# A change to a kernel

A Trainium2 kernel in raw Bass. Each change is traced through the code before it is run; then its result is given, and at the end why.

## The inputs

From the reference program:

~~~python
kernel_name = 'mk_adj_resnorm_d2_adj_r2_41788c'
_drawn_inputs = setup_inputs
def setup_inputs(seed: int=0):
    np.random.seed(seed)
    _w = jnp.asarray
    def _rec_inputs():
        import jax
        import jax.numpy as jnp
        _gk = jax.random.key(seed)
        x = -0.0002928 + 1 * jax.random.normal(jax.random.fold_in(_gk, 1), (2048, 256), jnp.float32)
        _a = jax.random.bernoulli(jax.random.fold_in(_gk, 2), 0.00195312, (2048, 2048))
        _a = jnp.logical_or(_a, jnp.swapaxes(_a, -1, -2))
        _a = jnp.logical_or(_a, jnp.eye(2048, dtype=bool))
        _af = _a.astype(jnp.float32)
        _af = _af * jax.random.uniform(jax.random.fold_in(_gk, 3), (2048, 2048), jnp.float32, 0.05, 5.41998)
        adj = _af
        return (x, adj)
    x, adj = _rec_inputs()
    def _L0_gnn_setup():
        import jax, jax.numpy as jnp
        import numpy as np
        N = 4096
        D = 256
        EPS = 1e-12
        key = jax.random.key(seed)
        k1, k2 = jax.random.split(key)
        cur = jax.random.normal(k1, (N, D), dtype=jnp.float32)
        incidence_m = jax.random.normal(k2, (N, N), dtype=jnp.float32)
        return {'cur': cur, 'incidence_m': incidence_m}
    _L0_gnn_all = _L0_gnn_setup()
    _L0_gnn_in = {k: v for k, v in _L0_gnn_all.items() if k in ()}
    del _L0_gnn_all
    def _L1_gnn_setup():
        import jax, jax.numpy as jnp
        import numpy as np
        N = 4096
        D = 256
        key = jax.random.key(seed)
        ks = jax.random.split(key, 6)
        s = 1.0 / np.sqrt(D)
        return {'x': jax.random.normal(ks[0], (N, D), jnp.float32), 'spatial_encoding': jax.random.normal(ks[1], (N, N), jnp.float32), 'edge_encoding': jax.random.normal(ks[2], (N, N), jnp.float32), 'Wq': jax.random.normal(ks[3], (D, D), jnp.float32) * s, 'bq': jnp.zeros((D,), jnp.float32), 'Wk': jax.random.normal(ks[4], (D, D), jnp.float32) * s, 'bk': jnp.zeros((D,), jnp.float32), 'Wv': jax.random.normal(ks[5], (D, D), jnp.float32) * s, 'bv': jnp.zeros((D,), jnp.float32)}
    _L1_gnn_all = _L1_gnn_setup()
    _L1_gnn_in = {k: v for k, v in _L1_gnn_all.items() if k in ('Wq', 'bq', 'Wk', 'bk', 'Wv', 'bv')}
    del _L1_gnn_all
    return {'x': x, 'adj': adj, 'L1_gnn_Wq': _L1_gnn_in['Wq'], 'L1_gnn_bq': _L1_gnn_in['bq'], 'L1_gnn_Wk': _L1_gnn_in['Wk'], 'L1_gnn_bk': _L1_gnn_in['bk'], 'L1_gnn_Wv': _L1_gnn_in['Wv'], 'L1_gnn_bv': _L1_gnn_in['bv']}
def setup_inputs(seed=0):
    import zlib
    import numpy as np
    out = dict(_drawn_inputs(seed))
    spreads = {'L1_gnn_bq': (0.0, 0.332), 'L1_gnn_bk': (0.0, 0.8), 'L1_gnn_bv': (0.0, 0.1)}
    factors = {}
    for name, (base, spread) in spreads.items():
        noise = np.random.default_rng([zlib.crc32(name.encode()), seed]).standard_normal(out[name].shape)
        drawn = base * np.exp(spread * noise) if base else spread * noise
        out[name] = jnp.asarray(drawn.astype(out[name].dtype))
    for name, factor in factors.items():
        out[name] = (out[name] * factor).astype(out[name].dtype)
    return out
~~~

## The kernel

This version passes the check below. Parts that the changes do not touch are left out, as marked.

~~~python
from contextlib import ExitStack
import numpy as np
import concourse.bass as bass
from concourse import mybir
F32 = mybir.dt.float32
F16 = mybir.dt.float16
BF16 = mybir.dt.bfloat16
ALU = mybir.AluOpType
ACT = mybir.ActivationFunctionType
AX = mybir.AxisListType
P = 128
LANES = 4
BANK = LANES * P
# ... lines 14 to 19 left out
def gnn_layers(nc, x, adj, wq, wk, wv_t, bq, bk, bv, out):
    N, D = x.shape
    NT = N // P
    KD = D // P
    NG = N // BANK
    HALF = N // 2
    RING = 4
# ... lines 27 to 29 left out
    with ExitStack() as ctx:
        def sb(name, shape, dt=F32):
            return ctx.enter_context(nc.sbuf_tensor(name, shape, dt))
        def ps(name, shape, dt=F32):
            return ctx.enter_context(nc.psum_tensor(name, shape, dt))
        def sem(name):
            return ctx.enter_context(nc.semaphore(name))
        ident = sb("ident", [P, P])
        ones = sb("ones", [P, P])
        minus_half = sb("minus_half", [P, 1])
        xs = sb("xs", [P, NT, D])
        x_split = sb("x_split", [P, NT, 2 * D], F16)
        wq_s = sb("wq_s", [P, KD, D])
        wk_s = sb("wk_s", [P, KD, D])
        wv_s = sb("wv_s", [P, KD, D])
        bq_s = sb("bq_s", [P, KD])
        bk_s = sb("bk_s", [P, KD])
        bv_s = sb("bv_s", [P, D])
        bq_wide = sb("bq_wide", [P, KD, P])
        g_hi = sb("g_hi", [P, KD, D], F16)
        g_lo = sb("g_lo", [P, KD, D], F16)
        y_bias = sb("y_bias", [P, KD])
        wv_u = sb("wv_u", [P, KD, D + 2])
        wv_hi = sb("wv_hi", [P, KD, D + 2], F16)
        wv_lo = sb("wv_lo", [P, KD, D + 2], F16)
        c_bias = sb("c_bias", [P, 1])
        adj_s = sb("adj_s", [P, RING, N])
        score = adj_s[:, RING - 2, :]
# ... lines 58 to 68 stand in the diff
        deg_parts = sb("deg_parts", [P, 2])
        deg_r = sb("deg_r", [P, NT])
        z = sb("z", [P, D])
# ... lines 72 to 75 left out
        x1_t = [sb(f"x1_t{i}", [P, D]) for i in range(2)]
        xt_hi = sb("xt_hi", [P, KD, N], F16)
        xt_lo = sb("xt_lo", [P, KD, N], F16)
        v_split = sb("v_split", [P, NT, 2 * D], F16)
        c_row = sb("c_row", [P, NT])
        y_t = sb("y_t", [P, KD, N])
        yt_hi = [sb(f"yt_hi{i}", [P, KD, P], F16) for i in range(2)]
        yt_lo = [sb(f"yt_lo{i}", [P, KD, P], F16) for i in range(2)]
        chunk_max = sb("chunk_max", [P, NG])
# ... lines 85 to 87 left out
        den = sb("den", [P, 1])
        den_r = sb("den_r", [P, NT])
# ... lines 90 to 100 stand in the diff
        w_loaded = sem("w_loaded")
        const_ready = sem("const_ready")
        ident_ready = sem("ident_ready")
        x_hi_done = sem("x_hi_done")
        x_split_done = sem("x_split_done")
# ... lines 106 to 108 left out
        g_split_done = sem("g_split_done")
# ... lines 110 to 112 left out
        sign_done = sem("sign_done")
        mask0_done = sem("mask0_done")
        count_done = sem("count_done")
        head_floor = sem("head_floor")
# ... lines 117 to 130 stand in the diff
        z_done = sem("z_done")
        stats_done = sem("stats_done")
# ... lines 133 to 139 left out
        xt_lo_done = sem("xt_lo_done")
# ... lines 141 to 144 left out
        y_kept = sem("y_kept")
        y_hi_done = sem("y_hi_done")
        y_lo_done = sem("y_lo_done")
        qk_done = sem("qk_done")
# ... lines 149 to 152 left out
        exp_done = sem("exp_done")
        den_r_done = sem("den_r_done")
        out_ready = sem("out_ready")
        out_stored = [sem(f"out_stored{i}") for i in range(2)]
        adj_rows = adj.rearrange("(t p) n -> t p n", p=P)
        out_rows = out.rearrange("(t p) d -> t p d", p=P)
        x_rows = x.rearrange("(t p) d -> p t d", p=P)
        XT = NT // NG
        def dma_count(n, b):
            return (n + 2 - b) * 8
        def wait_apart(eng, settled, *awaited):
            for reg, _, value in awaited:
                eng.reg_mov(reg, value)
            eng.wait_ge(settled, 1)
            for reg, semaphore, _ in awaited:
                eng.wait_ge(semaphore, reg)
# ... lines 169 to 176 stand in the diff
                if not isinstance(n, int) or n >= 2:
                    sp.wait_ge(adj_loaded[b], dma_count(n - 2, b))
                sp.dma_start(adj_s[:, bass.ds(n % RING, 1), :], adj_rows[n, :, :]).then_inc(adj_loaded[b], 16)
            def load_adj2(t, b, first=False):
                if first:
                    sp.wait_ge(inc_done, NT - RING + t + 1)
# ... lines 183 to 194 stand in the diff
            sp.dma_start(adj_s[:, 0, 0:HALF], adj_rows[0, :, 0:HALF]).then_inc(adj_half_loaded, 16)
            sp.dma_start(adj_s[:, 0, HALF:N], adj_rows[0, :, HALF:N]).then_inc(adj_loaded[0], 16)
# ... lines 197 to 233 stand in the diff
            pool_value = pool.alloc_register("pool_value")
            nc.gpsimd.memset(minus_half[:, :], -0.5).then_inc(const_ready, 1)
            nc.gpsimd.memset(ones[:, :], 1.0).then_inc(const_ready, 1)
            nc.gpsimd.memset(ident[:, :], 0.0).then_inc(const_ready, 1)
            pool.wait_ge(const_ready, 3)
            nc.gpsimd.affine_select(out=ident[:, :], in_=ident[:, :], compare_op=ALU.not_equal, fill=1.0,
                                    base=0, pattern=[[-1, P]], channel_multiplier=1).then_inc(ident_ready, 1)
            def head_norm(n, b):
                wait_apart(pool, const_ready, (pool_value, count_done, n + 1))
                nc.gpsimd.tensor_scalar(head_r[:, b:b + 1], count[:, b:b + 1], HEAD_EPS ** 2, None,
                                        ALU.max).then_inc(head_floor, 1)
                pool.wait_ge(head_floor, n + 1)
                nc.gpsimd.tensor_tensor(head_r[:, b:b + 1], head_r[:, b:b + 1], minus_half[:, :],
                                        ALU.pow).then_inc(head_done, 1)
# ... lines 248 to 250 left out
                                        ALU.pow).then_inc(rstd_done, 1)
            def keep_x1(t, b):
# ... lines 253 to 267 stand in the diff
            with pool.Fori(0, NT) as t:
                row_rstd(t + NT)
        @block.tensor
        def _(pe):
            def weights():
                pe.wait_ge(w_loaded, 16 * 6)
                pe.wait_ge(bq_wide_done, KD)
                for m in range(KD):
                    for k in range(KD):
                        nc.tensor.matmul(ps_w[:, m * D:(m + 1) * D], wq_s[:, k, m * P:(m + 1) * P],
                                         wk_s[:, k, :], start=(k == 0), stop=(k == KD - 1))
                for m in range(KD):
                    for k in range(KD):
                        nc.tensor.matmul(ps_b[:, m:m + 1], wk_s[:, k, m * P:(m + 1) * P], bq_s[:, k:k + 1],
                                         start=(k == 0), stop=(k == KD - 1))
                for m in range(KD):
                    for k in range(KD):
                        nc.tensor.matmul(ps_b[:, KD + m:KD + m + 1], wq_s[:, k, m * P:(m + 1) * P],
                                         bk_s[:, k:k + 1], start=(k == 0), stop=(k == KD - 1))
                for k in range(KD):
# ... lines 288 to 313 stand in the diff
                                               ident[:, :])
                last.then_inc(xt_done, 1)
            def v_y_product(t, first=False):
                pe.wait_ge(xt_lo_done, t + 1)
                if not first:
                    pe.wait_ge(v_lo_done, t)
                xh = [xt_hi[:, k, bass.ts(t, P)] for k in range(KD)]
                xl = [xt_lo[:, k, bass.ts(t, P)] for k in range(KD)]
                for k in range(KD):
                    for a, (left, right) in enumerate(((xh, wv_hi), (xh, wv_lo), (xl, wv_hi))):
# ... lines 324 to 331 stand in the diff
                        for a, (left, right) in enumerate(((g_hi, xh), (g_hi, xl), (g_lo, xh))):
# ... lines 333 to 362 stand in the diff
                if not first:
                    pe.wait_ge(score_done, t * NG + (c + 1 - NG))
                cs = slice(c * BANK, (c + 1) * BANK)
                for k in range(KD):
                    for a, (left, right) in enumerate(((yt_hi[b], xt_hi), (yt_hi[b], xt_lo), (yt_lo[b], xt_hi))):
# ... lines 368 to 393 stand in the diff
                ts = slice(g * XT, (g + 1) * XT)
                act.dma_start(xs[:, ts, :], x_rows[:, ts, :]).then_inc(x_loaded[g], 16)
# ... lines 396 to 398 left out
            for name, src in ((wq_s, wq), (wk_s, wk), (wv_s, wv_t)):
                act.dma_start(name[:, :, :], src.rearrange("(k p) d -> p k d", p=P)).then_inc(w_loaded, 16)
            def sign_tile(n, b):
                act.wait_ge(adj_loaded[b], dma_count(n, b))
                if not isinstance(n, int) or n >= 2:
                    act.wait_ge(count_done, n)
                nc.scalar.activation(sign[:, :], adj_s[:, bass.ds(n % RING, 1), :], ACT.Sign).then_inc(sign_done, 1)
            def mask_tile(n, b):
                act.wait_ge(inc_done, n)
# ... lines 408 to 417 stand in the diff
                                     ps_xt[:, 0:KD * P].rearrange("p (k n) -> p k n", k=KD),
                                     ACT.Copy, scale=X_SCALE).then_inc(xt_hi_done, 1)
            def v_y_tile(t):
                act.wait_ge(v_done, t + 1)
                nc.scalar.activation(c_row[:, bass.ds(t, 1)], ps_v[:, D:D + 1], ACT.Identity,
                                     scale=2 * DEG_SCALE / (X_SCALE * W_SCALE), bias=c_bias[:, :])
                nc.scalar.activation(v_split[:, bass.ds(t, 1), 0:D], ps_v[:, 0:D], ACT.Copy,
                                     scale=1.0 / (X_SCALE * W_SCALE)).then_inc(v_hi_done, 1)
                act.wait_ge(y_done, t + 1)
                for m in range(KD):
# ... lines 428 to 463 stand in the diff
                                     scale=W_SCALE).then_inc(g_hi_done, 1)
# ... lines 465 to 526 stand in the diff
                nc.vector.scalar_tensor_tensor(out=z[:, :], in0=ps_o[b][:, 0:D], scalar=scale,
                                               in1=base, op0=ALU.mult, op1=ALU.add).then_inc(z_done, 1)
                dve.wait_ge(z_done, n + 1)
# ... lines 530 to 534 left out
            def normalise(n, dst, done):
                dve.wait_ge(rstd_done, n + 1)
                nc.vector.tensor_scalar(dst, z[:, :], mv[:, 0:1], rstd[:, :], ALU.subtract,
                                        ALU.mult).then_inc(done, 1)
            def edge(t, b):
                dve.wait_ge(deg_r_done, t + 1)
                if not isinstance(t, int) or t > 0:
                    dve.wait_ge(x1_done, t)
                residual(t, xs[:, bass.ds(t, 1), :], b, deg_r[:, bass.ds(t, 1)])
            def x1_tile(t, b, reuse=True):
                if reuse:
                    dve.wait_ge(xt_done, t - 1)
                    dve.wait_ge(x1_kept, t - 1)
                normalise(t, x1_t[b][:, :], x1_done)
            def xt_lo_tile(t):
                dve.wait_ge(xt_hi_done, t + 1)
                nc.vector.scalar_tensor_tensor(out=xt_lo[:, :, bass.ts(t, P)],
                                               in0=ps_xt[:, 0:KD * P].rearrange("p (k n) -> p k n", k=KD),
                                               scalar=X_SCALE, in1=xt_hi[:, :, bass.ts(t, P)],
                                               op0=ALU.mult, op1=ALU.subtract).then_inc(xt_lo_done, 1)
            def v_lo_tile(t):
                dve.wait_ge(v_hi_done, t + 1)
                nc.vector.scalar_tensor_tensor(out=v_split[:, bass.ds(t, 1), D:2 * D], in0=ps_v[:, 0:D],
# ... lines 558 to 574 stand in the diff
            dve.wait_ge(adj_loaded[0], 16)
            nc.vector.tensor_scalar(mask[:, HALF:N], adj_s[:, 0, HALF:N], 0.0, 0.0, ALU.is_gt, ALU.add,
                                    accum_out=deg_parts[:, 1:2]).then_inc(mask0_done, 1)
# ... lines 578 to 587 stand in the diff
            dve.wait_ge(head_done, 1)
# ... lines 589 to 613 stand in the diff
                nc.vector.tensor_scalar(bq_wide[:, k, :], ones[:, :], bq_s[:, k:k + 1], None,
# ... lines 615 to 622 stand in the diff
                                    ALU.mult).then_inc(w_bias_done, 1)
            for k in range(KD):
                nc.vector.tensor_scalar(wv_u[:, k, D:D + 2], ps_b[:, KD + k:KD + k + 1].to_broadcast([P, 2]),
                                        W_SCALE, None, ALU.mult).then_inc(wv_u_done, 1)
            dve.wait_ge(g_hi_done, KD)
            for m in range(KD):
                nc.vector.scalar_tensor_tensor(out=g_lo[:, m, :], in0=ps_w[:, m * D:(m + 1) * D], scalar=W_SCALE,
                                               in1=g_hi[:, m, :], op0=ALU.mult,
# ... lines 631 to 644 stand in the diff
                    if not isinstance(t, int) or t > 0:
                        dve.wait_ge(exp_done, t)
                wait_apart(dve, x_split_done, (dve_value, qk_done, t * NG + c + 1))
                cs = slice(c * BANK, (c + 1) * BANK)
                nc.vector.tensor_tensor_reduce(score[:, cs], ps_s[c][:, :], adj_s[:, b, cs], 1.0, -3.0e38,
                                               ALU.add, ALU.max, chunk_max[:, c:c + 1]).then_inc(score_done, 1)
            def softmax_bias(t):
                dve.wait_ge(score_done, t * NG + NG)
                nc.vector.tensor_reduce(row_max[:, :], chunk_max[:, :], AX.X, ALU.max).then_inc(row_max_done, 1)
                dve.wait_ge(row_max_done, t + 1)
                nc.vector.scalar_tensor_tensor(out=top[:, :], in0=row_max[:, :], scalar=2.0,
                                               in1=c_row[:, bass.ds(t, 1)], op0=ALU.mult,
                                               op1=ALU.add).then_inc(top_done, 1)
# ... lines 658 to 667 stand in the diff
                    dve.wait_ge(out_ready, t)
                else:
                    dve.wait_ge(x1_done, NT)
                residual(t + NT, xs[:, bass.ds(t, 1), :], b, den_r[:, bass.ds(t, 1)])
            def out_tile(t, b, reuse=True):
                if reuse:
                    dve.wait_ge(out_stored[b], dma_count(t - 2, b))
                normalise(t + NT, out_t[b][:, :], out_ready)
            def y_lo_tile(t, b):
# ... lines 677 to 697 stand in the diff
            score_chunk(0, 0, 0)
# ... lines 699 to 720 stand in the diff
    def blocks(b):
# ... lines 722 to 739 left out
~~~

## The check

Each version is built for the chip and then run in the instruction-level simulator with its race detector on. The run must end, and the outputs must be finite and agree with the reference within bounds. A version can fail by a data race, a semaphore race, a deadlock, NaN or inf, wrong values, a read of memory that it has not written, or a refusal by the build. The simulator fills memory that was never written with NaN and refuses most reads of bytes that still belong to an earlier tile.

## Change 1, to the kernel above

~~~diff
--- before.py
+++ after.py
@@ -58,11 +58,9 @@
         prob = adj_s[:, RING - 1, :]
         sign = sb("sign", [P, N], BF16)
         mask = sb("mask", [P, N], BF16)
-        inc = sb("inc", [P, N])
+        inc = [sb(f"inc{i}", [P, N]) for i in range(2)]
         count = sb("count", [P, 2])
         head_r = sb("head_r", [P, 2])
-        row_hi = [sb(f"row_hi{i}", [P, N], F16) for i in range(2)]
-        row_lo = [sb(f"row_lo{i}", [P, N], F16) for i in range(2)]
         t_hi = [sb(f"t_hi{i}", [P, NT, P], F16) for i in range(2)]
         t_lo = [sb(f"t_lo{i}", [P, NT, P], F16) for i in range(2)]
         deg = sb("deg", [P, 1])
@@ -90,11 +88,10 @@
         out_t = [sb(f"out_t{i}", [P, D]) for i in range(2)]
         ps_o = [ps(f"ps_o{i}", [P, BANK]) for i in range(2)]
         ps_s = [ps(f"ps_s{i}", [P, BANK]) for i in range(NG)]
-        ps_xt = ps("ps_xt", [P, BANK])
-        ps_v = ps("ps_v", [P, BANK])
-        ps_y = ps_s[NG - 1]
-        ps_w = ps_s[0]
-        ps_b = ps_s[1]
+        ps_t = [ps(f"ps_t{i}", [P, BANK]) for i in range(2)]
+        ps_xt, ps_v = ps_t
+        ps_y = ps_xt
+        ps_w, ps_b = ps_t
         adj_loaded = [sem(f"adj_loaded{i}") for i in range(2)]
         adj_half_loaded = sem("adj_half_loaded")
         x_loaded = [sem(f"x_loaded{i}") for i in range(NG)]
@@ -117,14 +114,9 @@
         head_done = sem("head_done")
         inc0_done = sem("inc0_done")
         inc_done = sem("inc_done")
-        hi0_done = sem("hi0_done")
+        trans_done = sem("trans_done")
         hi_done = sem("hi_done")
-        lo0_done = sem("lo0_done")
         lo_done = sem("lo_done")
-        hi0_turned = sem("hi0_turned")
-        lo0_turned = sem("lo0_turned")
-        hi_turned = [sem(f"hi_turned{i}") for i in range(2)]
-        lo_turned = [sem(f"lo_turned{i}") for i in range(2)]
         prod_done = sem("prod_done")
         deg_done = sem("deg_done")
         deg_r_done = sem("deg_r_done")
@@ -169,8 +161,6 @@
         block = ctx.enter_context(nc.Block())
         @block.sync
         def _(sp):
-            sp_value = sp.alloc_register("sp_value")
-            sp_value2 = sp.alloc_register("sp_value2")
             def load_adj1(n, b):
                 if not isinstance(n, int) or n >= RING:
                     sp.wait_ge(inc_done, n - (RING - 1))
@@ -183,12 +173,6 @@
                 else:
                     sp.wait_ge(score_done, (t - 1) * NG)
                 sp.dma_start(adj_s[:, b, :], adj_rows[t, :, :]).then_inc(adj_loaded[b], 16)
-            def turn(n, b, first=False):
-                free = [] if first else [(sp_value2, prod_done, n - 1)]
-                wait_apart(sp, adj_loaded[0], (sp_value, hi_done, n + 1), *free)
-                sp.dma_start_transpose(t_hi[b][:, :, :], row_hi[b][:, :]).then_inc(hi_turned[b], 16)
-                wait_apart(sp, adj_loaded[0], (sp_value, lo_done, n + 1))
-                sp.dma_start_transpose(t_lo[b][:, :, :], row_lo[b][:, :]).then_inc(lo_turned[b], 16)
             def store_out(t, b):
                 sp.wait_ge(out_ready, t + 1)
                 sp.dma_start(out_rows[t, :, :], out_t[b][:, :]).then_inc(out_stored[b], 16)
@@ -197,37 +181,20 @@
             load_adj1(1, 1)
             load_adj1(2, 0)
             load_adj1(3, 1)
-            for h in range(2):
-                hs = slice(h * HALF, (h + 1) * HALF)
-                ts = slice(h * NT // 2, (h + 1) * NT // 2)
-                sp.wait_ge(hi0_done, h + 1)
-                sp.dma_start_transpose(t_hi[0][:, ts, :], row_hi[0][:, hs]).then_inc(
-                    hi_turned[0] if h else hi0_turned, 16)
-                sp.wait_ge(lo0_done, h + 1)
-                sp.dma_start_transpose(t_lo[0][:, ts, :], row_lo[0][:, hs]).then_inc(
-                    lo_turned[0] if h else lo0_turned, 16)
-            turn(1, 1, first=True)
-            with sp.Fori(2, NT - 3, 2) as n:
-                for b in range(2):
-                    load_adj1(n + b + 2, b)
-                    turn(n + b, b)
+            with sp.Fori(4, NT - 1, 2) as n:
+                for b in range(2):
+                    load_adj1(n + b, b)
             for b in range(2):
                 load_adj2(b, b, first=True)
-                turn(NT - 2 + b, b)
-            turn(NT, 0)
             load_adj2(2, 0)
-            turn(NT + 1, 1)
             load_adj2(3, 1)
             with sp.Fori(2, NT - 3, 2) as t:
                 for b in range(2):
-                    turn(t + b + NT, b)
                     load_adj2(t + b + 2, b)
                     store_out(t + b - 2, b)
+            for t in range(NT - 4, NT):
+                store_out(t, t % 2)
             for b in range(2):
-                turn(2 * NT - 2 + b, b)
-                store_out(NT - 4 + b, b)
-            for b in range(2):
-                store_out(NT - 2 + b, b)
                 sp.wait_ge(out_stored[b], 16 * (NT // 2))
         @block.gpsimd
         def _(pool):
@@ -253,15 +220,16 @@
                 pool.wait_ge(x1_done, t + 1)
                 nc.gpsimd.tensor_tensor(xs[:, bass.ds(t, 1), :], x1_t[b][:, :], bv_s[:, :],
                                         ALU.add).then_inc(x1_kept, 1)
-            for n in range(4):
+            for n in range(3):
                 head_norm(n, n % 2)
             pool.wait_ge(w_loaded, 16 * 6)
             pool.wait_ge(x_split_done, NG)
             with pool.Fori(0, NT - 5, 2) as t:
                 for b in range(2):
+                    head_norm(t + b + 3, 1 - b)
                     row_rstd(t + b)
-                    head_norm(t + b + 4, b)
                     keep_x1(t + b, b)
+            head_norm(NT - 1, 1)
             for t in range(NT - 4, NT):
                 row_rstd(t)
                 keep_x1(t, t % 2)
@@ -288,26 +256,22 @@
                     last = nc.tensor.matmul(ps_b[:, 2 * KD:2 * KD + 1], bq_wide[:, k, :], bk_s[:, k:k + 1],
                                             start=(k == 0), stop=(k == KD - 1))
                 last.then_inc(g_done, 1)
-            def hi_part(b, right, js):
-                for j in js:
-                    for c in range(2):
-                        nc.tensor.matmul(ps_o[b][:, 0:D], t_hi[b][:, j, :], right[:, j, c * D:(c + 1) * D],
-                                         start=(j == 0 and c == 0), stop=False)
-            def lo_part(b, right, js):
-                for j in js:
-                    last = nc.tensor.matmul(ps_o[b][:, 0:D], t_lo[b][:, j, :], right[:, j, 0:D],
-                                            start=False, stop=(j == NT - 1))
-                return last
-            def product(n, b, right, free=True):
-                if free:
-                    pe.wait_ge(z_done, n - 1)
-                pe.wait_ge(hi_turned[b], dma_count(n, b))
-                hi_part(b, right, range(NT))
-                pe.wait_ge(lo_turned[b], dma_count(n, b))
-                lo_part(b, right, range(NT)).then_inc(prod_done, 1)
+            def transpose_group(src, g, bank):
+                for i in range(LANES):
+                    c = (g * LANES + i) * P
+                    last = nc.tensor.transpose(bank[:, i * P:(i + 1) * P], src[:, c:c + P], ident[:, :])
+                last.then_inc(trans_done, 1)
+            def product_group(b, g, right):
+                for j in range(g * LANES, (g + 1) * LANES):
+                    for a, (left, c) in enumerate(((t_hi[b], 0), (t_hi[b], D), (t_lo[b], 0))):
+                        last = nc.tensor.matmul(ps_o[b][:, 0:D], left[:, j, :], right[:, j, c:c + D],
+                                                start=(j == 0 and a == 0), stop=(j == NT - 1 and a == 2))
+                if g == NG - 1:
+                    last.then_inc(prod_done, 1)
             def x1_transpose(t, b, first=False):
                 pe.wait_ge(x1_done, t + 1)
                 if not first:
+                    pe.wait_ge(y_kept, (t - 1) * KD)
                     pe.wait_ge(xt_lo_done, t)
                 for k in range(KD):
                     last = nc.tensor.transpose(ps_xt[:, k * P:(k + 1) * P], x1_t[b][:, k * P:(k + 1) * P],
@@ -324,8 +288,6 @@
                         last = nc.tensor.matmul(ps_v[:, 0:D + 2], left[k], right[:, k, :],
                                                 start=(k == 0 and a == 0), stop=(k == KD - 1 and a == 2))
                 last.then_inc(v_done, 1)
-                if not first:
-                    pe.wait_ge(y_kept, t * KD)
                 for m in range(KD):
                     gs = slice(m * P, (m + 1) * P)
                     for k in range(KD):
@@ -333,30 +295,44 @@
                             last = nc.tensor.matmul(ps_y[:, gs], left[:, k, gs], right[k],
                                                     start=(k == 0 and a == 0), stop=(k == KD - 1 and a == 2))
                 last.then_inc(y_done, 1)
-            def layer1_step(s, b, z=True, vy=True, free=True):
-                product(s, b, x_split, free)
-                if z:
-                    x1_transpose(s - 1, 1 - b, first=not vy)
-                if vy:
-                    v_y_product(s - 2, first=(vy == "first"))
+            def layer1_step(t, b, trans=True, prod=True, vy=True, xt=True, first=False):
+                for g in range(NG):
+                    if trans:
+                        if g == 0:
+                            pe.wait_ge(inc_done, t + 1)
+                        if not first:
+                            pe.wait_ge(lo_done, t * NG + (g + 1 - NG))
+                        transpose_group(inc[b], g, ps_s[g])
+                    if prod:
+                        if g == 0 and xt:
+                            pe.wait_ge(z_done, t - 1)
+                        pe.wait_ge(lo_done, t * NG + (g + 1 - NG))
+                        product_group(1 - b, g, x_split)
+                    if g == 0 and vy:
+                        v_y_product(t - 3, first=(vy == "first"))
+                if xt:
+                    x1_transpose(t - 2, b, first=(vy is False))
+            pe.wait_ge(ident_ready, 1)
+            for g in range(NG):
+                if g % 2 == 0:
+                    pe.wait_ge(inc0_done, g // 2 + 1)
+                transpose_group(inc[0], g, ps_s[g])
+            for g in range(NG):
+                pe.wait_ge(x_split_done, g + 1)
+                pe.wait_ge(lo_done, g + 1)
+                product_group(0, g, x_split)
+            pe.wait_ge(inc_done, 2)
+            for g in range(NG):
+                transpose_group(inc[1], g, ps_s[g])
             weights()
-            for h in range(2):
-                js = range(h * NT // 2, (h + 1) * NT // 2)
-                pe.wait_ge(x_split_done, (h + 1) * NG // 2)
-                pe.wait_ge(hi_turned[0] if h else hi0_turned, 16)
-                hi_part(0, x_split, js)
-                pe.wait_ge(lo_turned[0] if h else lo0_turned, 16)
-                last = lo_part(0, x_split, js)
-            last.then_inc(prod_done, 1)
-            pe.wait_ge(ident_ready, 1)
-            layer1_step(1, 1, vy=False, free=False)
+            layer1_step(2, 0, vy=False)
             pe.wait_ge(wv_hi_done, 2)
             pe.wait_ge(g_split_done, KD)
-            layer1_step(2, 0, vy="first")
-            layer1_step(3, 1)
-            with pe.Fori(4, NT - 1, 2) as s:
-                for b in range(2):
-                    layer1_step(s + b, b)
+            layer1_step(3, 1, vy="first")
+            with pe.Fori(4, NT - 1, 2) as t:
+                for b in range(2):
+                    layer1_step(t + b, b)
+            layer1_step(NT, 0, trans=False)
             def qk_chunk(t, b, c, first):
                 if c == 0:
                     pe.wait_ge(y_lo_done, t + 1)
@@ -368,26 +344,33 @@
                         last = nc.tensor.matmul(ps_s[c][:, :], left[:, k, :], right[:, k, cs],
                                                 start=(k == 0 and a == 0), stop=(k == KD - 1 and a == 2))
                 last.then_inc(qk_done, 1)
-            def layer2_step(t, b, qk=True, pv=True):
-                if qk:
-                    for c in range(NG):
-                        qk_chunk(t, b, c, first=not pv and t == 0)
-                if pv:
-                    product(t + (NT - 2), b, v_split)
+            def layer2_step(t, b, qk=True, first=False):
+                for c in range(NG):
+                    if qk:
+                        qk_chunk(t, b, c, first=False)
+                    if c == 0:
+                        pe.wait_ge(exp_done, t)
+                    if not (first and c < 2):
+                        pe.wait_ge(lo_done, (t + (NT - 1)) * NG + (c - 1))
+                    transpose_group(prob, c, ps_t[c % 2])
+                pe.wait_ge(z_done, t + (NT - 2))
+                for g in range(NG):
+                    pe.wait_ge(lo_done, (t + (NT - 1)) * NG + g + 1)
+                    product_group(1 - b, g, v_split)
             v_y_product(NT - 2)
+            pe.wait_ge(lo_done, NT * NG)
             for c in range(NG - 1):
                 qk_chunk(0, 0, c, first=True)
             x1_transpose(NT - 1, 1)
             v_y_product(NT - 1)
+            qk_chunk(0, 0, NG - 1, first=True)
             pe.wait_ge(y_kept, NT * KD)
-            qk_chunk(0, 0, NG - 1, first=True)
-            layer2_step(1, 1, pv=False)
             pe.wait_ge(v_lo_done, NT)
+            layer2_step(1, 1, first=True)
             with pe.Fori(2, NT - 1, 2) as t:
                 for b in range(2):
                     layer2_step(t + b, b)
-            for t in range(NT, NT + 2):
-                layer2_step(t, t % 2, qk=False)
+            layer2_step(NT, 0, qk=False)
         @block.scalar
         def _(act):
             for g in range(NG):
@@ -408,10 +391,9 @@
                 act.wait_ge(sign_done, n)
                 nc.scalar.activation(mask[:, :], sign[:, :], ACT.Relu,
                                      accum_out=count[:, b:b + 1]).then_inc(count_done, 1)
-            def hi_tile(n, b, src, reuse=True):
-                if reuse:
-                    act.wait_ge(hi_turned[b], dma_count(n - 2, b))
-                nc.scalar.copy(row_hi[b][:, :], src).then_inc(hi_done, 1)
+            def hi_group(n, b, g, bank):
+                act.wait_ge(trans_done, n + 1)
+                nc.scalar.copy(t_hi[b][:, g * LANES:(g + 1) * LANES, :], bank[:, :]).then_inc(hi_done, 1)
             def xt_hi_tile(t):
                 act.wait_ge(xt_done, t + 1)
                 nc.scalar.activation(xt_hi[:, :, bass.ts(t, P)],
@@ -428,36 +410,36 @@
                     nc.scalar.activation(y_t[:, m, bass.ts(t, P)], ps_y[:, m * P:(m + 1) * P], ACT.Identity,
                                          scale=Y_SCALE / (X_SCALE * W_SCALE),
                                          bias=y_bias[:, m:m + 1]).then_inc(y_kept, 1)
-            def layer1_step(s, b, inc_ahead=True, mask_ahead=True, xt=True, vy=True):
+            def x_hi_part(g):
+                ts = slice(g * XT, (g + 1) * XT)
+                act.wait_ge(x_loaded[g], 16)
+                nc.scalar.copy(x_split[:, ts, 0:D], xs[:, ts, :]).then_inc(x_hi_done, 1)
+            def layer1_step(t, b, trans=True, ahead=True, xt=True, reuse=True):
                 if xt:
-                    xt_hi_tile(s - 2)
-                if vy:
-                    v_y_tile(s - 3)
-                if mask_ahead:
-                    sign_tile(s + 3, 1 - b)
-                if inc_ahead:
-                    act.wait_ge(inc_done, s + 3)
-                    hi_tile(s + 2, b, inc[:, :])
-                if mask_ahead:
-                    mask_tile(s + 3, 1 - b)
-            for h in range(2):
-                hs = slice(h * HALF, (h + 1) * HALF)
-                act.wait_ge(inc0_done, h + 1)
-                nc.scalar.copy(row_hi[0][:, hs], inc[:, hs]).then_inc(hi0_done, 1)
-            act.wait_ge(hi0_done, 2)
-            act.sem_inc(hi_done, 1)
+                    xt_hi_tile(t - 3)
+                if trans and reuse:
+                    act.wait_ge(prod_done, t - 1)
+                for g in range(NG):
+                    if trans:
+                        hi_group(t * NG + g, b, g, ps_s[g])
+                    if g == 0 and xt:
+                        v_y_tile(t - 3)
+                    if g == 1 and ahead:
+                        sign_tile(t + 2, b)
+                    if g == 2 and ahead:
+                        mask_tile(t + 2, b)
+            x_hi_part(0)
+            x_hi_part(1)
             sign_tile(1, 1)
-            act.wait_ge(inc_done, 1)
-            act.wait_ge(sign_done, 1)
-            nc.scalar.activation(mask[:, :], sign[:, :], ACT.Relu, accum_out=count[:, 1:2]).then_inc(count_done, 1)
+            for g in range(NG):
+                hi_group(g, 0, g, ps_s[g])
+                if g == 1:
+                    mask_tile(1, 1)
+                    x_hi_part(2)
+            x_hi_part(3)
             sign_tile(2, 0)
-            act.wait_ge(inc_done, 2)
-            hi_tile(1, 1, inc[:, :], reuse=False)
             mask_tile(2, 0)
-            sign_tile(3, 1)
-            act.wait_ge(inc_done, 3)
-            hi_tile(2, 0, inc[:, :])
-            mask_tile(3, 1)
+            layer1_step(1, 1, xt=False, reuse=False)
             act.wait_ge(g_done, 1)
             for m in range(KD):
                 nc.scalar.activation(g_hi[:, m, :], ps_w[:, m * D:(m + 1) * D], ACT.Copy,
@@ -465,62 +447,61 @@
             act.wait_ge(wv_u_done, 2 * KD)
             nc.scalar.copy(wv_hi[:, :, :], wv_u[:, :, :]).then_inc(wv_hi_done, 1)
             act.wait_ge(w_bias_done, 2)
-            layer1_step(1, 1, xt=False, vy=False)
-            layer1_step(2, 0, vy=False)
+            layer1_step(2, 0, xt=False)
             layer1_step(3, 1)
-            with act.Fori(4, NT - 5, 2) as s:
-                for b in range(2):
-                    layer1_step(s + b, b)
-            layer1_step(NT - 4, 0)
-            layer1_step(NT - 3, 1, mask_ahead=False)
-            layer1_step(NT - 2, 0, inc_ahead=False, mask_ahead=False)
-            layer1_step(NT - 1, 1, inc_ahead=False, mask_ahead=False)
-            layer1_step(NT, 0, inc_ahead=False, mask_ahead=False)
+            with act.Fori(4, NT - 3, 2) as t:
+                for b in range(2):
+                    layer1_step(t + b, b)
+            layer1_step(NT - 2, 0, ahead=False)
+            layer1_step(NT - 1, 1, ahead=False)
+            layer1_step(NT, 0, trans=False, ahead=False)
             def y_hi_tile(t, b):
                 nc.scalar.copy(yt_hi[b][:, :, :], y_t[:, :, bass.ts(t, P)]).then_inc(y_hi_done, 1)
-            def layer2_step(t, b, first=False, y=True):
+            def layer2_step(t, b, pv=True, y=True):
+                if y:
+                    act.wait_ge(qk_done, t * NG)
+                    y_hi_tile(t + 1, 1 - b)
+                if pv:
+                    for g in range(NG):
+                        hi_group((t + (NT - 1)) * NG + g, 1 - b, g, ps_t[g % 2])
+                    act.wait_ge(den_r_done, t)
                 act.wait_ge(bias_done, t + 1)
-                if not first:
-                    act.wait_ge(den_r_done, t)
-                    act.wait_ge(lo_done, t + NT)
                 nc.scalar.activation(prob, score, ACT.Exp, scale=2.0, bias=exp_bias[:, :],
                                      accum_out=den[:, :]).then_inc(exp_done, 1)
-                act.wait_ge(exp_done, t + 1)
-                hi_tile(t + NT, b, prob)
-                if y:
-                    if not first:
-                        act.wait_ge(qk_done, t * NG)
-                    y_hi_tile(t + 1, 1 - b)
             act.wait_ge(y_kept, 2 * KD)
             y_hi_tile(0, 0)
             y_hi_tile(1, 1)
+            xt_hi_tile(NT - 2)
             v_y_tile(NT - 2)
             xt_hi_tile(NT - 1)
             v_y_tile(NT - 1)
             act.wait_ge(y_kept, NT * KD)
-            layer2_step(0, 0, first=True, y=False)
+            layer2_step(0, 0, pv=False, y=False)
             with act.Fori(1, NT - 2, 2) as t:
                 for b in range(2):
                     layer2_step(t + b, 1 - b)
             layer2_step(NT - 1, 1, y=False)
+            for g in range(NG):
+                hi_group((2 * NT - 1) * NG + g, 1, g, ps_t[g % 2])
         @block.vector
         def _(dve):
             dve_value = dve.alloc_register("dve_value")
             def inc_tile(n, b):
                 dve.wait_ge(head_done, n + 1)
-                dve.wait_ge(lo_done, n)
+                if not isinstance(n, int) or n >= 2:
+                    dve.wait_ge(trans_done, (n - 1) * NG)
                 dve.wait_ge(deg_r_done, n)
                 nc.vector.scalar_tensor_tensor(
-                    out=inc[:, :], in0=mask[:, :], scalar=head_r[:, b:b + 1],
+                    out=inc[b][:, :], in0=mask[:, :], scalar=head_r[:, b:b + 1],
                     in1=adj_s[:, bass.ds(n % RING, 1), :],
                     op0=ALU.mult, op1=ALU.add, accum_out=deg[:, :]).then_inc(inc_done, 1)
                 dve.wait_ge(inc_done, n + 1)
                 nc.vector.reciprocal(deg_r[:, bass.ds(n, 1)], deg[:, :]).then_inc(deg_r_done, 1)
-            def lo_tile(n, b, src, reuse=True):
+            def lo_group(n, b, g, bank):
                 dve.wait_ge(hi_done, n + 1)
-                if reuse:
-                    dve.wait_ge(lo_turned[b], dma_count(n - 2, b))
-                nc.vector.tensor_tensor(row_lo[b][:, :], src, row_hi[b][:, :],
+                nc.vector.tensor_tensor(t_lo[b][:, g * LANES:(g + 1) * LANES, :],
+                                        bank[:, :].rearrange("p (a n) -> p a n", a=LANES),
+                                        t_hi[b][:, g * LANES:(g + 1) * LANES, :],
                                         ALU.subtract).then_inc(lo_done, 1)
             def residual(n, base, b, scale):
                 dve.wait_ge(prod_done, n + 1)
@@ -558,17 +539,24 @@
                                                scalar=1.0 / (X_SCALE * W_SCALE),
                                                in1=v_split[:, bass.ds(t, 1), 0:D],
                                                op0=ALU.mult, op1=ALU.subtract).then_inc(v_lo_done, 1)
-            def layer1_step(s, b, ahead=True, xt=True, vy=True, reuse=True):
-                edge(s - 1, 1 - b)
+            def layer1_step(t, b, trans=True, ahead=True, z=True, xt=True, reuse=True):
+                if xt:
+                    xt_lo_tile(t - 3)
+                if z:
+                    edge(t - 2, b)
+                if trans:
+                    lo_group(t * NG, b, 0, ps_s[0])
                 if ahead:
-                    inc_tile(s + 2, b)
+                    inc_tile(t + 1, 1 - b)
+                if z:
+                    x1_tile(t - 2, b, reuse)
+                if trans:
+                    lo_group(t * NG + 1, b, 1, ps_s[1])
                 if xt:
-                    xt_lo_tile(s - 2)
-                if vy:
-                    v_lo_tile(s - 3)
-                x1_tile(s - 1, 1 - b, reuse)
-                if ahead:
-                    lo_tile(s + 2, b, inc[:, :])
+                    v_lo_tile(t - 3)
+                if trans:
+                    lo_group(t * NG + 2, b, 2, ps_s[2])
+                    lo_group(t * NG + 3, b, 3, ps_s[3])
             dve.wait_ge(adj_half_loaded, 16)
             nc.vector.tensor_scalar(mask[:, 0:HALF], adj_s[:, 0, 0:HALF], 0.0, 0.0, ALU.is_gt, ALU.add,
                                     accum_out=deg_parts[:, 0:1]).then_inc(mask0_done, 1)
@@ -578,10 +566,8 @@
             dve.wait_ge(mask0_done, 2)
             nc.vector.tensor_tensor(count[:, 0:1], deg_parts[:, 0:1], deg_parts[:, 1:2],
                                     ALU.add).then_inc(count_done, 1)
-            def x_split_part(g):
+            def x_lo_part(g):
                 ts = slice(g * XT, (g + 1) * XT)
-                dve.wait_ge(x_loaded[g], 16)
-                nc.vector.tensor_copy(x_split[:, ts, 0:D], xs[:, ts, :]).then_inc(x_hi_done, 1)
                 dve.wait_ge(x_hi_done, g + 1)
                 nc.vector.tensor_tensor(x_split[:, ts, D:2 * D], xs[:, ts, :], x_split[:, ts, 0:D],
                                         ALU.subtract).then_inc(x_split_done, 1)
@@ -589,25 +575,21 @@
             for h in range(2):
                 hs = slice(h * HALF, (h + 1) * HALF)
                 nc.vector.scalar_tensor_tensor(
-                    out=inc[:, hs], in0=mask[:, hs], scalar=head_r[:, 0:1], in1=adj_s[:, 0, hs],
+                    out=inc[0][:, hs], in0=mask[:, hs], scalar=head_r[:, 0:1], in1=adj_s[:, 0, hs],
                     op0=ALU.mult, op1=ALU.add, accum_out=deg_parts[:, h:h + 1]).then_inc(inc0_done, 1)
             dve.wait_ge(inc0_done, 2)
             nc.vector.tensor_tensor(deg[:, :], deg_parts[:, 0:1], deg_parts[:, 1:2],
                                     ALU.add).then_inc(deg_done, 1)
-            for h in range(2):
-                hs = slice(h * HALF, (h + 1) * HALF)
-                dve.wait_ge(hi0_done, h + 1)
-                nc.vector.tensor_tensor(row_lo[0][:, hs], inc[:, hs], row_hi[0][:, hs],
-                                        ALU.subtract).then_inc(lo0_done, 1)
+            dve.sem_inc(inc_done, 1)
             dve.wait_ge(deg_done, 1)
             nc.vector.reciprocal(deg_r[:, 0:1], deg[:, :]).then_inc(deg_r_done, 1)
-            dve.wait_ge(lo0_done, 2)
-            dve.sem_inc(lo_done, 1)
-            dve.sem_inc(inc_done, 1)
-            for g in range(NG):
-                x_split_part(g)
+            for g in range(2):
+                x_lo_part(g)
+                lo_group(g, 0, g, ps_s[g])
+            for g in range(2, NG):
+                lo_group(g, 0, g, ps_s[g])
+                x_lo_part(g)
             inc_tile(1, 1)
-            lo_tile(1, 1, inc[:, :], reuse=False)
             dve.wait_ge(w_loaded, 16 * 6)
             dve.wait_ge(const_ready, 2)
             for k in range(KD):
@@ -615,8 +597,7 @@
                                         ALU.mult).then_inc(bq_wide_done, 1)
                 nc.vector.tensor_scalar(wv_u[:, k, 0:D], wv_s[:, k, :], W_SCALE, None,
                                         ALU.mult).then_inc(wv_u_done, 1)
-            inc_tile(2, 0)
-            lo_tile(2, 0, inc[:, :])
+            layer1_step(1, 1, z=False, xt=False)
             dve.wait_ge(g_done, 1)
             nc.vector.tensor_scalar(y_bias[:, :], ps_b[:, 0:KD], Y_SCALE, None, ALU.mult).then_inc(w_bias_done, 1)
             nc.vector.tensor_scalar(c_bias[:, :], ps_b[:, 2 * KD:2 * KD + 1], 2 * DEG_SCALE, None,
@@ -631,14 +612,14 @@
                                                op1=ALU.subtract).then_inc(g_split_done, 1)
             dve.wait_ge(wv_hi_done, 1)
             nc.vector.tensor_tensor(wv_lo[:, :, :], wv_u[:, :, :], wv_hi[:, :, :], ALU.subtract).then_inc(wv_hi_done, 1)
-            layer1_step(1, 1, xt=False, vy=False, reuse=False)
-            layer1_step(2, 0, vy=False, reuse=False)
-            layer1_step(3, 1)
-            with dve.Fori(4, NT - 3, 2) as s:
-                for b in range(2):
-                    layer1_step(s + b, b)
-            layer1_step(NT - 2, 0, ahead=False)
+            layer1_step(2, 0, xt=False, reuse=False)
+            layer1_step(3, 1, reuse=False)
+            with dve.Fori(4, NT - 3, 2) as t:
+                for b in range(2):
+                    layer1_step(t + b, b)
+            layer1_step(NT - 2, 0)
             layer1_step(NT - 1, 1, ahead=False)
+            layer1_step(NT, 0, trans=False, ahead=False)
             def score_chunk(t, b, c):
                 if c == 0:
                     dve.wait_ge(adj_loaded[b], dma_count(t + NT, b))
@@ -658,10 +639,9 @@
                 dve.wait_ge(top_done, t + 1)
                 nc.vector.scalar_tensor_tensor(out=exp_bias[:, :], in0=c_row[:, bass.ds(t, 1)], scalar=P_SHIFT,
                                                in1=top[:, :], op0=ALU.add, op1=ALU.subtract).then_inc(bias_done, 1)
-            def prob_lo_tile(t, b):
+            def row_sum(t):
                 dve.wait_ge(exp_done, t + 1)
                 nc.vector.reciprocal(den_r[:, bass.ds(t, 1)], den[:, :]).then_inc(den_r_done, 1)
-                lo_tile(t + NT, b, prob)
             def attend(t, b):
                 dve.wait_ge(den_r_done, t + 1)
                 if not isinstance(t, int) or t > 0:
@@ -677,21 +657,23 @@
                 dve.wait_ge(y_hi_done, t + 1)
                 nc.vector.tensor_tensor(yt_lo[b][:, :, :], y_t[:, :, bass.ts(t, P)], yt_hi[b][:, :, :],
                                         ALU.subtract).then_inc(y_lo_done, 1)
-            def layer2_step(t, b, z=True, y=True, reuse=True):
+            def layer2_step(t, b, z=True, pv=True, y=True, reuse=True):
                 if z:
-                    attend(t - 3, 1 - b)
+                    attend(t - 2, b)
+                if y:
+                    y_lo_tile(t + 1, 1 - b)
                 for c in range(NG):
                     score_chunk(t, b, c)
+                    if c == 0 and pv:
+                        row_sum(t - 1)
+                    if pv:
+                        lo_group((t + (NT - 1)) * NG + c, 1 - b, c, ps_t[c % 2])
                     if z and c == 1:
-                        out_tile(t - 3, 1 - b, reuse)
+                        out_tile(t - 2, b, reuse)
                 softmax_bias(t)
-                if y:
-                    y_lo_tile(t + 1, 1 - b)
-                prob_lo_tile(t, b)
             y_lo_tile(0, 0)
             y_lo_tile(1, 1)
             xt_lo_tile(NT - 2)
-            v_lo_tile(NT - 3)
             edge(NT - 1, 1)
             v_lo_tile(NT - 2)
             x1_tile(NT - 1, 1)
@@ -699,22 +681,26 @@
             score_chunk(0, 0, 1)
             xt_lo_tile(NT - 1)
             score_chunk(0, 0, 2)
+            v_lo_tile(NT - 1)
             score_chunk(0, 0, 3)
             softmax_bias(0)
-            v_lo_tile(NT - 1)
-            prob_lo_tile(0, 0)
             dve.wait_ge(x1_kept, NT)
             layer2_step(1, 1, z=False)
-            layer2_step(2, 0, z=False)
+            layer2_step(2, 0, reuse=False)
             layer2_step(3, 1, reuse=False)
-            layer2_step(4, 0, reuse=False)
-            with dve.Fori(5, NT - 2, 2) as t:
-                for b in range(2):
-                    layer2_step(t + b, 1 - b)
+            with dve.Fori(4, NT - 3, 2) as t:
+                for b in range(2):
+                    layer2_step(t + b, b)
+            layer2_step(NT - 2, 0)
             layer2_step(NT - 1, 1, y=False)
-            for t in range(NT, NT + 3):
-                attend(t - 3, (t - 3) % 2)
-                out_tile(t - 3, (t - 3) % 2)
+            attend(NT - 2, 0)
+            row_sum(NT - 1)
+            for g in range(NG):
+                lo_group((2 * NT - 1) * NG + g, 1, g, ps_t[g % 2])
+                if g == 0:
+                    out_tile(NT - 2, 0)
+            attend(NT - 1, 1)
+            out_tile(NT - 1, 1)
 def kernel(x, adj, L1_gnn_Wq, L1_gnn_bq, L1_gnn_Wk, L1_gnn_bk, L1_gnn_Wv, L1_gnn_bv):
     import concourse.bacc as bacc
     from concourse.bass_utils import run_bass_kernel_spmd
~~~

### Trace

1. The hunks in order, with N=2048, D=256, NT=16, KD=2, NG=4, BANK=512:
 - Buffers: `inc` becomes two tiles; `row_hi` and `row_lo` (F16, two each) go.
 - PSUM: `ps_t[0..1]` replace `ps_xt` and `ps_v`. `ps_y` moves from `ps_s[3]` onto `ps_xt`; `ps_w, ps_b` move from `ps_s[0..1]` to `ps_t[0..1]`.
 - Semaphores: `trans_done` comes in; the `*_turned`, `hi0_done` and `lo0_done` ones go.
 - sync: the DMA transposes go; loads and stores remain.
 - gpsimd: `head_norm` is re-ordered ahead of `row_rstd`.
 - tensor: `transpose_group` and `product_group` come in; the `y_kept` wait moves from `v_y_product` to `x1_transpose`; the schedules are rebuilt.
 - scalar: `hi_group` reads PSUM into `t_hi`; `x_hi_part` moves here; new step order.
 - vector: `lo_group`, a double-buffered `inc_tile`, and a new step order in both layers.

2. Space. PSUM holds 2 `ps_o`, 4 `ps_s` and 2 `ps_t`, which is 8 banks of 2 KiB, exactly the limit. In SBUF one more `inc` adds 8 KiB per partition, and the four F16 rows removed give back 16 KiB. Operands: the transposes are fp32 into fp32 PSUM against fp32 `ident`; `hi_group` and `lo_group` read PSUM on the scalar and vector engines, which is allowed. This closes.

3. The `ps_s` banks in layer 1. Tile t, group g goes to `ps_s[g]` after `pe.wait_ge(lo_done, t * NG + (g + 1 - NG))`. For t=2, g=0 that is 5, so group 0 of tile 1 (number 4) has been subtracted, and `lo_group` itself waits on `hi_done`. Tile 1 at the start has no such wait, but `product_group(0, g, ...)` has already waited for `lo_done` up to 4. Closed.

4. `t_hi` and `t_lo` reuse. Tile t writes `t_hi[b]` after `act.wait_ge(prod_done, t - 1)`: for t=2, value 1, product 0 finished. `t_lo[b]` is written after the matching `hi_done`. The product of tile t-1 waits `lo_done >= (t-1)*NG + g + 1`. Closed.

5. `inc[b]` reuse. `inc_tile(n)` waits `trans_done >= (n-1)*NG`: n=2 gives 4, the transposes of tile 0; n=15 gives 56, tiles 0..13. `mask_tile(n)` waits `inc_done >= n`, so the previous reader of `mask` is finished. Closed.

6. Start-up, is there a cycle? The scalar engine runs hi groups 0 and 1, then `mask_tile(1)` needing `inc_done >= 1`, supplied by `dve.sem_inc(inc_done, 1)` after `inc0_done >= 2` and `deg_done`'s producer is issued; no scalar work beyond group 1 is needed. `inc_tile(2)` needs `head_norm(2)` and so `mask_tile(2)`, which needs `inc_done >= 2` from `inc_tile(1)`. `inc_tile(4)` needs `head_norm(4)`, which follows `keep_x1(0)` and `x1_done >= 1`, from vector step 2, before step 3. No cycle.

7. `ps_w` and `ps_b` on `ps_t`. The first new write of `ps_t[0]` is `x1_transpose(0)` at the end of tensor step 2, after `x1_done >= 1`. `x1_tile(0)` is behind the `g_lo` reads in the vector queue, which is strict FIFO, and those waited for `g_hi_done >= 2`. `v_y_product(0)` waits for `wv_hi_done` 2 and `g_split_done` 2, behind the `ps_b` reads. Closed.

8. `ps_y` on `ps_xt`: three users share columns 0:256 of `ps_t[0]`. `x1_transpose(T)` writes them and `xt_hi_tile`/`xt_lo_tile` read them; `v_y_product(T)` then overwrites them with y, after `pe.wait_ge(xt_lo_done, t + 1)`, which closes that side. The scalar engine reads y in `v_y_tile(T)` and increments `y_kept` twice. Next comes `x1_transpose(T+1)`. Does it wait for that read?

9. In the tensor `layer1_step(t)` the order is `v_y_product(t - 3, ...)` at g=0 and `x1_transpose(t - 2, ...)` at the end. For T=t-2 the y in the bank belongs to T-1. Safe reuse needs tiles 0..T-1 kept, `y_kept >= T*KD`. The new line is `pe.wait_ge(y_kept, (t - 1) * KD)`, which covers tiles 0..T-2 only.
 - Step 3: `v_y_product(0)` then `x1_transpose(1)` waits for `y_kept >= 0`, no wait at all; 2 is needed.
 - Step 8: `v_y_product(5)` then `x1_transpose(6)` waits for 10; 12 is needed.
 - Tail: `v_y_product(14)` then `x1_transpose(15)` waits for 28; 30 is needed.

10. Could another wait order it in step 3? `x1_transpose(1)` also waits `x1_done >= 2` and `xt_lo_done >= 1`.
 - `xt_lo_tile(0)` precedes `v_y_product(0)`.
 - `x1_tile(1)` sits in vector step 3 behind `lo_group(12)`, which needs `hi_done >= 13`. The scalar engine issues `hi_group(12)` before `v_y_tile(0)`, so this proves nothing of the y read.
 - `inc_tile(4)` needs `count_done >= 5`, from `mask_tile(4)` in scalar step 2.
 - `row_rstd(1)` on gpsimd follows `head_norm(4)`, with the same count.
 - The vector's `v_lo_tile(0)`, which depends on `v_hi_done`, comes after `x1_tile(1)`, and `v_hi_done` is raised before the y read in any case.
 - The tensor waits for groups 1..3 ask `lo_done` of at most 12, tile 2.
 So nothing orders the two `ps_y` activations against the transposes. In the printed tail, `qk_chunk(0, 0, c)` needs only `y_lo_done >= 1`, again no cover.

11. Consequence: the tensor engine may write `ps_t[0]` while the scalar engine has yet to read, or is reading, the same bytes. The Trainium skill (PSUM page) says that two engines on one bank and quadrant at once raise a collision and that the hardware does not arbitrate. The intervening product matmuls give time but no order.

12. Layer 2. `ps_t[c % 2]` reuse waits `lo_done >= (t+15)*4 + c - 1`: t=1, c=2 gives 65, group 64 done, right. The first use follows `y_kept >= 32` and `v_lo_done >= 16`. `prob` is rewritten after the hi groups have waited for all its transposes. `ps_s[c]` uses `score_done`. `den` is guarded by `den_r_done`. Tail counts: last groups 124..127 match `(2*NT-1)*NG`. No cycle appears.

13. Sync: loads 4..15 in layer 1, stores 0..11 in the loop and 12..15 after it; counts agree with `16 * (NT // 2)`. Closed.

14. Weighing: one fault found, the `y_kept` wait one tile short, first met at `x1_transpose(1)` against `v_y_tile(0)`. The missing order exists on every schedule, so the race detector should report it before values are compared. Wrong values would be the fallback if the detector judged by actual overlap. The forecast is a data race on `ps_t[0]`.

Verdict before the run: it fails with a data race (chance of passing: 7 in 100).

### Result

The version failed with a data race.

~~~text
PsumBankConflict: PSUM bank conflict (core 0): PE WRITE(ps_t0) and the earlier Activation READ(ps_t0) both use PSUM bank 6, partitions 0-31, and nothing orders them: the earlier instruction is Activation instruction #43 and engine PE is only synchronized with Activation instructions through #39.
Prior Instruction I-1519 : ACT Activation out=[dt.float32@y_t_set+2048:[[4096, 128], [1, 128]]] in=[dt.float32@ps_t0_set+128:[[512, 128], [1, 128]], dt.float32@y_bias_set+1:[[2, 128], [1, 1]], 0.125, 0] func=ActivationFunctionType.Identity  update:S[y_kept]++1
Current Instruction I-561 :  PE Matmult wait:S[xt_lo_done]>=1 out=[dt.float32@ps_t0_set:[[512, 128], [1, 128]]] in=[dt.float32@ident_set:[[128, 128], [1, 128]], dt.float32@x1_t1_set:[[256, 128], [1, 128]]] start_tensor_calc=True stop_tensor_calc=True is_transpose=True tile_size=(128, 128) tile_position=(0, 0) 
~~~

## Trying a fix

Steps 8 to 10 found this fault. `Activation instruction #43` reads the second half of y tile 0 from `ps_t0`; the PE transpose reads `x1_t1`, so it is `x1_transpose(1)`. Its bound `(t - 1) * KD` is 0 there; `t * KD` gives the required `y_kept` 2.

~~~diff
--- before.py
+++ after.py
@@ -272,5 +272,5 @@
                 pe.wait_ge(x1_done, t + 1)
                 if not first:
-                    pe.wait_ge(y_kept, (t - 1) * KD)
+                    pe.wait_ge(y_kept, t * KD)
                     pe.wait_ge(xt_lo_done, t)
                 for k in range(KD):
~~~

The wait becomes 2, 12 and 30 for tiles 1, 6 and 15, covering every earlier y read of the bank. It should not deadlock: the scalar engine runs `v_y_tile(t - 3)` at group 0 of the same step, before anything that needs the new transpose, and the tail also runs `v_y_tile(NT - 2)` first. The `ps_v` reads and the layer 2 counts appear closed. The remaining risk is a second fault in the large reschedule or in a left-out line. Chance of passing: 86 in 100.

The patched version failed with a semaphore race.

~~~text
SemaphoreRace: Activation (I-1594) waits for semaphore $100 adj_loaded0 >= 128, which can be met by SP (I-82) (incremented it to 128) and also by SP (I-105) (incremented it to 144): on hardware the wait may pass after either.
~~~

### A second try, on top of the first

The `PsumBankConflict` is gone; a second fault that it hid now shows. `dma_count(14, 0)` is 128, so the Activation wait is that of `sign_tile(14, 0)`. The eighth load on `adj_loaded[0]`, tile 14, makes 128; `load_adj2(0, 0, first=True)` makes 144. The latter waits only for `inc_done` 13, and `inc_tile(12)` orders it after neither the wait nor load 14. Change 1 removed `turn(13, 1)` from sync: its wait for `hi_done` 14 came after `sign_tile(14)`. A repair can put the new increment after the counted ones, as `load_adj1` does with `dma_count(n - 2, b)`. `load_adj2(1, 1, first=True)` has the same slip against `sign_tile(15, 1)`. In the shared `first` branch, `dma_count(t + NT - 2, b)` is 128 for both. Later loads follow the vector waits through `score_done`.

~~~diff
--- before.py
+++ after.py
@@ -171,4 +171,5 @@
                 if first:
                     sp.wait_ge(inc_done, NT - RING + t + 1)
+                    sp.wait_ge(adj_loaded[b], dma_count(t + NT - 2, b))
                 else:
                     sp.wait_ge(score_done, (t - 1) * NG)
~~~

Each first layer 2 load now follows the completion of loads 14 or 15, so the increment to 144 comes after every increment that the scalar wait of 128 counts. No cycle arises, because sync issued those loads earlier and they need only `inc_done` up to 12. The later `adj_loaded` and `out_stored` increments appear ordered by `score_done` and `out_ready`. A further fault in the reschedule or in left-out lines remains possible. Chance of passing: 88 in 100.

The patched version passed the check.

The run confirms both waits together; the patched version was not run on a chip. It cures both faults: the first layer 2 load now waits until load 14 has landed, and the second until load 15 has. Waiting for `count_done` of `NT + t - 1` there would also serve, since `mask_tile(14)` follows `sign_tile(14)`. The forecast's "they need only `inc_done` up to 12" is false: loads 14 and 15 also wait for `adj_loaded[b]` 112.

## Why change 1 failed

A PSUM bank may be rewritten once its last reader is known to be finished, and the Trainium skill's PSUM page sets that rule by bank and quadrant, not by address. Before the change, y used `ps_s[NG - 1]`, a bank that the x1 transposes do not write, guarded by `pe.wait_ge(y_kept, t * KD)` in `v_y_product`.

A chip has no such order either: an overlap raises a collision or spoils y, and the hardware does not arbitrate (not run).

The second fault has its own rule. Between DMAs on one semaphore, an increment that a `>=` wait does not count must be ordered after that wait, or after the increments that it counted. The Trainium skill's DMA page gives the ground: the engines of one DMA finish independently, so two DMAs in flight on one semaphore can fill each other's count. Before the change, the `hi_done` waits in `turn` supplied the order for both loads: `turn(13, 1)` before `load_adj2(0, 0, first=True)`, and `turn(14, 0)` before `load_adj2(1, 1, first=True)`.

The trace in hindsight. The forecast was right about the first failure. Step 9 decided it, and step 10 closed the other routes. The result settles step 14's doubt whether the detector needs actual overlap, and bears out that `x1_transpose(1)` meets the fault first. The later pairs, tiles 6 and 15, were not reached in that run; the patched version keeps the shared bank with the corrected count and passed with them in it.

The weighing of one fault was too low. Step 13 counted the loads and stores on sync and called that closed, but equal totals say nothing of the order of increments. It did not ask what kept the load that brings `adj_loaded[0]` to 144 behind the scalar wait for 128 once the `turn` calls were gone.

To carry over. When a PSUM result is moved into a bank that another product already uses, recount every wait before the next write of that bank against the last reader of the moved result, since a count that is one tile short leaves exactly that reader unordered. When work is removed from a queue, ask also which later DMA increments its waits had kept in order.
